# A change to a kernel

A Trainium2 kernel in raw Bass. Each change is traced through the code before it is run; then its result is given, and at the end why.

## The inputs

From the reference program:

~~~python
kernel_name = 'mk_decoder_postln_d1_seqx_r8_9449c5'
~~~

The reference program's inputs, by name, type and shape:

~~~text
x: float32 [32, 64, 128]
ctx_1024: float32 [32, 64, 128]
mask_BxS2_bf1: bool [32, 64]
L0_attn_beta: float32 [16]
L0_attn_Wq: float32 [128, 128]
L0_attn_bq: float32 [128]
L0_attn_Wk: float32 [128, 128]
L0_attn_bk: float32 [128]
L0_attn_Wv: float32 [128, 128]
L0_attn_bv: float32 [128]
L0_attn_Wo: float32 [128, 128]
L0_attn_bo: float32 [128]
L0_xattn_W_q: float32 [128, 128]
L0_xattn_W_kv: float32 [128, 256]
L0_xattn_W_c: float32 [128, 128]
L0_ffn_w_gate: float32 [128, 8]
L0_ffn_c_fc: float32 [8, 128, 384]
L0_ffn_c_proj: float32 [8, 192, 128]
~~~

## The kernel

This version passes the check below. Parts that the changes do not touch are left out, as marked.

~~~python
from contextlib import ExitStack
import numpy as np
import concourse.bass as bass
from concourse import mybir
ALU = mybir.AluOpType
ACT = mybir.ActivationFunctionType
AX = mybir.AxisListType
F32 = mybir.dt.float32
BF16 = mybir.dt.bfloat16
U32 = mybir.dt.uint32
U8 = mybir.dt.uint8
S, B, C = 32, 64, 128
N = S * B
H, D = 16, 8
T = 128
NT = N // T
CT = 4
CH = CT * T
NC = N // CH
G = 4
I = H // G
# ... lines 22 to 27 left out
UW = UT * T
E, K2, CAP = 8, 2, 512
F = 192
FR = F - 128
ROW = C + 2
EPS = 1e-5
SP_SLOTS, POOL_SLOTS = range(0, 4), range(4, J)
YS = 6
UNUSED = 1e6
GROUPS = [(0, 5), (5, 5), (10, 2), (12, 2), (14, 2)]
NG = len(GROUPS)
# ... lines 39 to 51 stand in the diff
HEAD_MAJOR = (8 * (P_ // 64) + P_ % 8) * D + 2 * (P_ % 32 // 8) + P_ % 64 // 32
def constants():
    k = np.zeros((128, K_COLS), np.float32)
    k[:, K_ID:K_ID + 128] = np.eye(128)
    k[:, K_TRI:K_TRI + 128] = np.triu(np.ones((128, 128)), 1)
    s = np.arange(S)
    k[:, K_CAUSAL:K_CAUSAL + S] = (s[None, :] >= (np.arange(128) % S)[:, None])
    w = (1.0 / np.float32(10000.0) ** (np.arange(1, D + 1, 2, dtype=np.float32) / np.float32(D))).astype(np.float32)
    d = HEAD_MAJOR % D
    angle = np.arange(1, B + 1, dtype=np.float32)[None, :] * w[d // 2][:, None]
    sign = np.where(d % 2 == 0, -1.0, 1.0)[:, None]
    scale = 1.0 / np.sqrt(np.float64(D))
    k[:, K_COSQ:K_COSQ + B] = np.cos(angle) * scale
    k[:, K_SINQ:K_SINQ + B] = np.sin(angle) * sign * scale
    k[:, K_COSK:K_COSK + B] = np.cos(angle)
    k[:, K_SINK:K_SINK + B] = np.sin(angle) * sign
    k[:, K_EXP:K_EXP + E] = np.arange(E)
    k[0, K_BASE:K_BASE + E] = N * np.arange(E)
    rest = np.float64(-1e9)
    for r in range(3):
        bits = np.array([rest], np.float32).view(np.uint32) & np.uint32(0xFFFF0000)
        part = bits.view(np.float32)[0]
        for p in (r, 64 + r):
            k[p, K_COEF:K_COEF + 3] = (1.0, part, -part)
        rest -= np.float64(part)
    assert rest == 0
    k[:, K_COEF + 3] = EPS
    k[:, K_EPS4] = 4 * EPS
    k[:, K_SLOT:K_SLOT + J] = (P_[:, None] % 8 == np.arange(J)[None, :])
    dest = (np.arange(NT)[None, :, None] + NT * np.arange(T)[:, None, None] + N * np.arange(K2)[None, None, :])
    blank = np.zeros((128, CT, ROW), np.float32)
    blank.view(np.uint32)[:, :, C] = int(UNUSED)
    return k, dest.astype(np.uint32).reshape(128, NT * K2), blank.reshape(128, CT * ROW)
def decoder_layer(nc, xT_d, ctxT_d, mask_d, maskT_d, cols_d, w1_d, w2_d, wg_d, fc_d, proj_d, const_d, dest_d, blank_d, out):
    with ExitStack() as ctx:
        def sb(name, shape, dt=F32):
            return ctx.enter_context(nc.sbuf_tensor(name, shape, dt))
        def sem(name):
            return ctx.enter_context(nc.semaphore(name))
# ... lines 91 to 94 left out
        x1T = sb("x1T", [128, N])
        w1 = sb("w1", [128, 4, 128])
        w2 = sb("w2", [128, W2_COLS])
# ... lines 98 to 101 left out
        cst = sb("cst", [128, K_COLS])
# ... lines 103 to 125 left out
        stats = sb("stats", [128, 3 * NT, 6])
        mv = sb("mv", [128, 3 * NT, 2])
        lnv = sb("lnv", [128, 3 * NT])
        r0 = sb("r0", [128, 3 * NT])
        r1 = sb("r1", [128, 3 * NT])
        r2 = sb("r2", [128, 3 * NT])
        rstd = sb("rstd", [128, 3 * NT])
        shift = sb("shift", [128, 3 * NT])
# ... lines 134 to 138 left out
        SETS = [[soft[:, n, :] for n in range(4)],
# ... lines 140 to 142 left out
                [x1T[:, n * CH:(n + 1) * CH] for n in range(4)]]
# ... lines 144 to 147 left out
        xrow = early[:, 0:NT * K2 * ROW].rearrange("p (t k n) -> p t k n", t=NT, k=K2)
# ... lines 149 to 153 left out
        et = [wflat[:, e * CT * ROW:(e + 1) * CT * ROW].rearrange("p (j n) -> p j n", j=CT) for e in range(E)]
        YB = E * CT * ROW
        ys = [wflat[:, YB + e * CT * C:YB + (e + 1) * CT * C].rearrange("p (j n) -> p j n", j=CT) for e in range(YS)]
        xeT = [ra[:, 0, :], ra[:, 1, :]]
        sil = [soft[:, 2 * i:2 * i + 2, :] for i in range(2)]
        hid = [work[:, 2 * i:2 * i + 2, :] for i in range(2)]
        vflat = VB[:, :, :, :, :].rearrange("p a x g v -> p (a x g v)")
        Y = [vflat[:, k * NT * C:(k + 1) * NT * C].rearrange("p (t c) -> p t c", c=C) for k in range(2)]
        Z = vflat[:, 2 * NT * C:3 * NT * C].rearrange("p (t c) -> p t c", c=C)
        R = vflat[:, 3 * NT * C:4 * NT * C].rearrange("p (t c) -> p t c", c=C)
        gl = sb("gl", [128, GT, E])
        ge = sb("ge", [128, GT, E])
        top = sb("top", [128, GT, E])
        order = sb("order", [128, GT, E], U32)
        g1 = sb("g1", [128, GT])
        pick = sb("pick", [128, K2, GT, E])
        mem = sb("mem", [128, GT, E], BF16)
        taken = sb("taken", [128, NG, E], BF16)
        base = sb("base", [128, E], BF16)
        pp = sb("pp", [128, K2, GT, E])
        slot = sb("slot", [128, NT, K2], U32)
        PA = ctx.enter_context(nc.psum_tensor("PA", [128, 2, 512], F32))
        PB = ctx.enter_context(nc.psum_tensor("PB", [128, 2, 512], F32))
        PG = ctx.enter_context(nc.psum_tensor("PG", [128, 2, 512], F32))
        P4, P5 = PG[:, 0, :], PG[:, 1, :]
        P6, P7 = (ctx.enter_context(nc.psum_tensor(f"P{i}", [128, 512], F32))[:, :] for i in (6, 7))
        PS2 = [PA, PB]
        ld_x = [sem(f"ld_x{c}") for c in range(NC)]
        ld_wqk, ld_wvo, ld_cst, ld_cols = sem("ld_wqk"), sem("ld_wvo"), sem("ld_cst"), sem("ld_cols")
        ld_ctx, ld_w2, ld_mask, ld_mcol, ld_dest, ld_blank = (
            sem(n) for n in ("ld_ctx", "ld_w2", "ld_mask", "ld_mcol", "ld_dest", "ld_blank"))
        ld_wg, ld_fc, ld_pj, init_d, picks_init = sem("ld_wg"), sem("ld_fc"), sem("ld_pj"), sem("init_d"), sem("picks_init")
        z_wide = [sem(f"z_wide{i}") for i in range(2)]
        z_vb = [sem(f"z_vb{i}") for i in range(2)]
        vn_ones, ones_ready = sem("vn_ones"), sem("ones_ready")
        pe_bias, bias_ready, sc_ready, xb_ready, xb_act = sem("pe_bias"), sem("bias_ready"), sem("sc_ready"), sem("xb_ready"), sem("xb_act")
        rows_ready, mcol_ready = sem("rows_ready"), sem("mcol_ready")
        act_chain, dve_chain, pool_chain = sem("act_chain"), sem("dve_chain"), sem("pool_chain")
        widened_pool = sem("widened_pool")
        widened = [sem(f"widened{i}") for i in range(2)]
        pe_qk, pe_v, pe_s1, pe_pv1, pe_out1, pe_t1 = (sem(n) for n in ("pe_qk", "pe_v", "pe_s1", "pe_pv1", "pe_out1", "pe_t1"))
        sp_abs, sp_lin, sp_exp, sp_ln, sp_c, sp_w, sp_done = (sem(n) for n in ("sp_abs", "sp_lin", "sp_exp", "sp_ln", "sp_c", "sp_w", "sp_done"))
        v_copied = sem("v_copied")
        vb1_in = [sem(f"vb1_in{i}") for i in range(2)]
        vb2_in = [sem(f"vb2_in{i}") for i in range(2)]
        p1_ready, rden1, o_norm1, o_ready1 = sem("p1_ready"), sem("rden1"), sem("o_norm1"), sem("o_ready1")
        mv1, r01, shift1, norm1, x1T_ready = sem("mv1"), sem("r01"), sem("shift1"), sem("norm1"), sem("x1T_ready")
        pe_k, k_evac, k_done, pe_q, q_evac, q_done, pe_q0, q0_mul, q0_done = (
            sem(n) for n in ("pe_k", "k_evac", "k_done", "pe_q", "q_evac", "q_done", "pe_q0", "q0_mul", "q0_done"))
        partner = [sem(f"partner{i}") for i in range(2)]
        pe_s2, max_ready, pe_sub, exp_done, pt_ready, pe_pv2 = (
            sem(n) for n in ("pe_s2", "max_ready", "pe_sub", "exp_done", "pt_ready", "pe_pv2"))
        rden2, o_norm2, o_ready2, pe_out2, mv2, r02, shift2, norm2 = (
            sem(n) for n in ("rden2", "o_norm2", "o_ready2", "pe_out2", "mv2", "r02", "shift2", "norm2"))
        pe_wg, wg_ready, gate_sub, gate_exp, mem_ready, taken_ready, pe_cum, slot_ready = (
            sem(n) for n in ("pe_wg", "wg_ready", "gate_sub", "gate_exp", "mem_ready", "taken_ready", "pe_cum", "slot_ready"))
        scattered, posted = sem("scattered"), sem("posted")
        et_in = [sem(f"et_in{e}") for e in range(E)]
        pe_te, xeT_ready, pe_ga, pe_lin, pe_mix, sil_a, sil_m, hid_ready, rest_ready, pe_y, ys_ready = (
            sem(n) for n in ("pe_te", "xeT_ready", "pe_ga", "pe_lin", "pe_mix", "sil_a", "sil_m", "hid_ready", "rest_ready", "pe_y", "ys_ready"))
        picked = [sem(f"picked{e}") for e in range(E)]
        y_in = [sem(f"y_in{c}") for c in range(NC)]
        mv3, r03, shift3, norm3, last_half = sem("mv3"), sem("r03"), sem("shift3"), sem("norm3"), sem("last_half")
        stored = sem("stored")
        def col(a, b=None):
            return cst[:, a:(a + 1 if b is None else b)]
        ident = cst[:, K_ID:K_ID + 128]
        QK_BANK = [P4, P5, P6, PB[:, 0, :], P4, P5, P6, P7]
        def out1(u):
            return (P4, P5)[u % 2]
        def out2(m, i):
            b, j = divmod(i, 3) if m < 2 else (m % 2, i)
            return PG[:, b, j * (C + E):(j + 1) * (C + E)]
        def cum_psum(m):
            return P6[:, 0:GROUPS[m][1] * E].rearrange("p (t e) -> p t e", e=E)
        def behind(k, off):
            return [m for m, (t0, n) in enumerate(GROUPS) if k == t0 + n - 1 + off]
        pv2 = P7[:, 0:I * G * V9]
        def upper(b):
            return mx2[:, b, :].bitcast(BF16)[:, 1:2 * H:2]
        def rotation(n):
            c, keys = ((0, True), (1, True), (1, False), (2, True), (2, False), (3, True), (3, False))[n]
            if keys:
                return c, keys, ra[:, c, :] if c < 2 else kT2[c]
            return c, keys, ra[:, (c + 1) % 2, :]
        def due(k, off):
            return [(k - off) // CT] if k >= off and (k - off) % CT == 0 and (k - off) // CT < NC else []
        def table(key_col):
            return cst[:, None, key_col:key_col + B].to_broadcast([128, CH // B, B])
# ... lines 243 to 246 left out
        def scatter(pool, m):
            t0, n = GROUPS[m]
            if m == 0:
                pool.wait_ge(init_d, 16 * E)
            pool.wait_ge(slot_ready, m + 1)
            for t in range(t0, t0 + n):
                pool.wait_ge(norm2, t + 1)
                for k in range(K2):
                    pool.indirect_dma_start(out=slots_d, out_offset=bass.IndirectOffsetOnAxis(ap=slot[:, t, k:k + 1], axis=0),
                                            in_=xrow[:, t, k, :], in_offset=None,
# ... lines 257 to 259 left out
        out_banks = [P6, P7, PB[:, 0, :], P5]
        HC = CH // 2
        turn0 = [P4[:, 0:HC], P5[:, 0:HC]]
        gate0 = [PA[:, 0, 0:HC], PB[:, 0, 0:HC]]
        lin0 = [PA[:, 1, 0:HC], P5[:, HC:CH]]
# ... lines 265 to 273 left out
        def _(sp):
# ... lines 275 to 356 left out
            for m, (t0, n) in enumerate(GROUPS):
                sp.wait_ge(norm2, t0 + n)
                for k in range(K2):
                    sp.dma_start(picks_v[k][:, t0:t0 + n, :], xrow[:, t0:t0 + n, k, 0:C]).then_inc(picks_init, 16)
# ... lines 361 to 367 left out
            out_v = out.rearrange("s b n -> (s b) n").rearrange("(t p) n -> p t n", p=T)
# ... lines 369 to 378 left out
        def _(pool):
            chain = [0]
            def link(ins):
                chain[0] += 1
                ins.then_inc(pool_chain, 1)
                pool.wait_ge(pool_chain, chain[0])
# ... lines 385 to 387 left out
            def rotate(n, cos, sin, dst, units=(0, 0, 0)):
# ... lines 389 to 392 left out
                pool.tensor_tensor(by_s(src), by_s(src), table(cos), ALU.mult)
                if units[1] > units[0]:
                    pool.wait_ge(shift1, units[1])
                link(pool.tensor_tensor(by_s(rb[:, s, :]), by_s(rb[:, s, :]), table(sin), ALU.mult))
                if units[2] > units[1]:
                    pool.wait_ge(shift1, units[2])
                return pool.tensor_tensor(dst, src, rb[:, s, :], ALU.add)
# ... lines 400 to 419 left out
            pool.tensor_scalar(mcol[:, :], mcol8[:, :], 1.0, 0.0, ALU.mult, ALU.add).then_inc(mcol_ready, 1)
# ... lines 421 to 437 left out
        def _(act):
            chain = [0]
            def link(ins):
                chain[0] += 1
                ins.then_inc(act_chain, 1)
                act.wait_ge(act_chain, chain[0])
            act.dma_start(cols[:, :], cols_d).then_inc(ld_cols, 16)
            act.dma_start(cst[:, :], const_d).then_inc(ld_cst, 16)
            act.preload_act_table_set("natural_log_exp_and_others")
            act.wait_ge(ld_cols, 16)
            link(act.activation(scol[:, 3:4], cols[:, 0:1], ACT.Exp, scale=-1.0))
            link(act.mul(scol[:, 0:1], scol[:, 3:4], float(D) ** -0.5))
            for r in range(2):
                act.activation(scol[:, 1 + r:2 + r], cols[:, 1 + r:2 + r], ACT.Copy, scale=scol[:, 0:1]).then_inc(sc_ready, 1)
            act.wait_ge(sc_ready, 2)
            def softplus(c, r):
# ... lines 454 to 457 left out
                act.activation(ebuf[n], QK_BANK[n], ACT.Abs, scale=scol[:, 0:1], bias=scol[:, 1 + r:2 + r]).then_inc(sp_abs, 1)
                act.activation(xlin[n], QK_BANK[n], ACT.Identity, scale=scol[:, 0:1], bias=scol[:, 1 + r:2 + r]).then_inc(sp_lin, 1)
                if n == 0:
                    act.wait_ge(pe_bias, 1)
                    act.activation(obias[:, :], PB[:, 1, 0:1], ACT.Identity, bias=cols[:, 3:4]).then_inc(bias_ready, 1)
                act.wait_ge(sp_abs, n + 1)
                act.activation(ebuf[n], ebuf[n], ACT.Exp, scale=-1.0).then_inc(sp_exp, 1)
                act.wait_ge(sp_exp, n + 1)
                act.activation(lbuf[n], ebuf[n], ACT.Ln, bias=1.0).then_inc(sp_ln, 1)
            def v_copy(n, bank):
# ... lines 468 to 474 left out
                act.copy(vn[:, n % 2, :, :, 0:D], bank[:, :].rearrange("p (i h d) -> p i h d", i=CT, h=H)).then_inc(v_copied, 1)
            def norm1_start(u):
# ... lines 477 to 479 left out
                link(act.activation(lnv[:, a:b], mv[:, a:b, 1], ACT.Ln, bias=col(K_COEF + 3)))
                act.activation(r0[:, a:b], lnv[:, a:b], ACT.Exp, scale=-0.5).then_inc(r01, 1)
            def apply1(u):
# ... lines 483 to 485 left out
                for i in range(UT):
                    t = UT * u + i
                    ins = act.activation(x1n[:, u % 2, i, :], out1(u)[:, i * T:(i + 1) * T], ACT.Identity,
                                         scale=rstd[:, t:t + 1], bias=shift[:, t:t + 1])
                ins.then_inc(norm1, 1)
            def x1T_copy(u):
# ... lines 492 to 495 left out
                dst = x1T[:, :].rearrange("p (s b) -> p b s", b=B)[:, u * nb:(u + 1) * nb, :]
                act.copy(dst, P6[:, 0:UW].rearrange("p (b s) -> p b s", s=S)).then_inc(x1T_ready, 1)
            def k_copy(c):
                act.wait_ge(pe_k, c + 1)
                act.wait_ge(sp_done, 4 if c < 2 else 2 * NC)
                act.copy(ra[:, c, :] if c < 2 else kT2[c], (P6 if c == 0 else P7)[:, :]).then_inc(k_evac, 1)
            def q_copy(c):
                act.wait_ge(pe_q, c)
                if c < 3:
                    act.wait_ge(k_done, c)
                else:
                    act.wait_ge(q_done, c - 2)
                act.copy(ra[:, (c + 1) % 2, :], P6[:, :]).then_inc(q_evac, 1)
            def residual_act(c):
                act.wait_ge(bias_ready, 1)
                act.wait_ge(ld_x[c], 16)
                act.activation(xb[:, c * CH:(c + 1) * CH], xT[:, c * CH:(c + 1) * CH], ACT.Identity, bias=obias[:, 0:1]).then_inc(xb_act, 1)
            def mask_rows():
                act.wait_ge(ld_cst, 16)
                act.wait_ge(ld_mask, 16)
                act.activation(nrow[:, :], mask8, ACT.Identity, scale=col(K_COEF + 2), bias=col(K_COEF + 1)).then_inc(rows_ready, 1)
# ... lines 517 to 523 stand in the diff
                softplus(c, 0)
                softplus(c, 1)
                if c == 1:
                    v_copy(1, P7)
                    act.dma_start(ctxT[:, :], ctxT_d).then_inc(ld_ctx, 16)
            act.dma_start(mcol8[:, :], maskT_d).then_inc(ld_mcol, 16)
            act.dma_start(blank[:, :], blank_d).then_inc(ld_blank, 16)
            act.dma_start(dest[:, :, :], dest_d.rearrange("p (t k) -> p t k", k=K2)).then_inc(ld_dest, 16)
            for k in range(2, NU + 5):
                if 5 <= k <= NU + 4:
                    x1T_copy(k - 5)
                if k == 2:
# ... lines 536 to 548 left out
                if k == 2:
                    v_copy(2, P7)
                    residual_act(2)
                    mask_rows()
                if k == 3:
                    residual_act(3)
            def exp2(t):
                act.wait_ge(pe_sub, t + 1)
                if t == 0:
                    act.wait_ge(mcol_ready, 1)
                if t >= 2:
# ... lines 560 to 565 stand in the diff
                act.wait_ge(mv2, t0 + n)
                link(act.activation(lnv[:, a:b], mv[:, a:b, 1], ACT.Ln, bias=col(K_COEF + 3)))
                act.activation(r0[:, a:b], lnv[:, a:b], ACT.Exp, scale=-0.5).then_inc(r02, 1)
            def apply2(m):
                t0, n = GROUPS[m]
# ... lines 571 to 577 stand in the diff
                for i in range(n):
                    t = NT + t0 + i
                    ins = act.activation(ge[:, i, :], gl[:, i, :], ACT.Exp, scale=rstd[:, t:t + 1], accum_out=g1[:, i:i + 1])
# ... lines 581 to 594 stand in the diff
                    act.wait_ge(shift2, m + 1)
                    gate_exp_step(m)
                    apply2(m)
                if k in QUERIES_AT:
                    q_copy(QUERIES_AT.index(k) + 2)
                if k in VALUES_AT:
                    v_copy(NC + 2 + VALUES_AT.index(k), P6)
                if k == 14:
                    act.wait_ge(sp_done, 2 * NC)
                    act.dma_start(fc[:, :, :], fc_d.rearrange("p (e f) -> p e f", e=E)).then_inc(ld_fc, 16)
                if k == 8:
# ... lines 606 to 613 left out
            def xeT_copy0(h):
                act.wait_ge(pe_te, h + 1)
                act.copy(xeT[0][:, half(h)], turn0[h]).then_inc(xeT_ready, 1)
# ... lines 617 to 622 left out
            def xeT_copy(e):
# ... lines 624 to 626 left out
                act.copy(xeT[e % 2], P4[:, :]).then_inc(xeT_ready, 1)
# ... lines 628 to 654 left out
            for c in range(NC + 1):
                if c < NC:
                    a, b = 2 * NT + c * CT, 2 * NT + (c + 1) * CT
                    act.wait_ge(mv3, CT * (c + 1))
                    link(act.activation(lnv[:, a:b], mv[:, a:b, 1], ACT.Ln, bias=col(K_EPS4)))
                    act.activation(r0[:, a:b], lnv[:, a:b], ACT.Exp, scale=-0.5).then_inc(r03, 1)
                if c:
                    act.wait_ge(shift3, c)
                    for t in range((c - 1) * CT, c * CT - (CT // 2 if c == NC else 0)):
                        act.activation(R[:, t, :], Z[:, t, :], ACT.Identity, scale=rstd[:, 2 * NT + t:2 * NT + t + 1],
                                       bias=shift[:, 2 * NT + t:2 * NT + t + 1]).then_inc(norm3, 1)
        @block.tensor
        def _(pe):
# ... lines 668 to 677 left out
            def project_v(n, bank):
                src = xT if n < NC else ctxT
                w = w1[:, 2, :] if n < NC else w2[:, 3 * C:4 * C]
                c = n % NC
                for i in range(CT):
                    t = c * CT + i
                    ins = pe.matmul(bank[:, i * C:(i + 1) * C], src[:, t * T:(t + 1) * T], w, start=True, stop=True)
                ins.then_inc(pe_v, 1)
            def scores1(u):
# ... lines 687 to 695 left out
                for i2 in range(UT):
                    for g in range(G):
                        for r in range(R2):
                            a = (i * UT + i2) * T + g * S
# ... lines 700 to 722 left out
            def project_out1(u):
# ... lines 724 to 733 left out
                for i in range(UT):
                    t = UT * u + i
                    o = out1(u)[:, i * T:(i + 1) * T]
                    pe.matmul(o, OT[:, u % 4, i * T:(i + 1) * T], w1[:, 3, :], start=True, stop=False)
                    ins = pe.matmul(o, xb[:, t * T:(t + 1) * T], ident, start=False, stop=True)
                ins.then_inc(pe_out1, 1)
            def turn1(u):
# ... lines 741 to 745 left out
                for i in range(UT):
                    ins = pe.transpose(P6[:, i * T:(i + 1) * T], x1n[:, u % 2, i, :], ident)
                ins.then_inc(pe_t1, 1)
            def project_k(c):
                if c == 0:
                    pe.wait_ge(ld_w2, 16)
# ... lines 752 to 757 left out
                pe.matmul((P6 if c == 0 else P7)[:, :], w2[:, 2 * C:3 * C], ctxT[:, c * CH:(c + 1) * CH], start=True, stop=True).then_inc(pe_k, 1)
# ... lines 759 to 795 left out
            def project_q0(hf):
# ... lines 797 to 801 left out
                for half in range(2):
                    bank = ((P4, P5), (P6, P7))[hf][half]
                    pe.matmul(bank[:, 0:CH // 2], w2[:, half * C:(half + 1) * C], x1T[:, hf * CH // 2:(hf + 1) * CH // 2],
                              start=True, stop=True).then_inc(pe_q0, 1)
            def project_q(c):
# ... lines 807 to 810 left out
                pe.matmul(P6[:, :], w2[:, 0:C], x1T[:, c * CH:(c + 1) * CH], start=True, stop=True).then_inc(pe_q, 1)
            def scores2(t):
# ... lines 813 to 822 left out
                for r in range(R2):
                    for q in range(2):
                        a = t * T + q * B
# ... lines 826 to 833 left out
                for r in range(R2):
                    for q in range(2):
                        a = i * T + q * B
# ... lines 837 to 856 left out
                for i in range(I):
                    for k in range(2):
                        for g in range(G):
                            h = I * g + i
                            ins = pe.matmul(pv2[32 * g:32 * g + 32, i * G * V9:(i + 1) * G * V9], PT[t % 2][:, h, k, :],
                                            VB[:, b, 2 * i2 + k, :, h * V9:(h + 1) * V9], start=(k == 0), stop=(k == 1))
                ins.then_inc(pe_pv2, 1)
            def gate_weights(n):
                if n == 0:
                    pe.wait_ge(ld_wg, 16)
                    pe.wait_ge(q0_done, 1)
# ... lines 868 to 874 stand in the diff
                if m == 0:
                    pe.wait_ge(wg_ready, 2)
                else:
                    last = m - 1 if m < 3 else m - 2
                    pe.wait_ge(norm2, sum(GROUPS[last]))
                    pe.wait_ge(mem_ready, last + 1)
                for i in range(n):
# ... lines 882 to 888 stand in the diff
                o = cum_psum(m)
                pe.wait_ge(mem_ready, m + 1)
                if m:
                    pe.wait_ge(taken_ready, m)
                    pe.wait_ge(slot_ready, m)
                else:
                    pe.wait_ge(q_evac, NC - 1)
                    pe.wait_ge(v_copied, 2 * NC)
                pe.matmul(o, tri[:, :], mem[:, 0:n, :], start=True, stop=True)
                pe.matmul(o, ones[:, :], base[:, None, :].to_broadcast([128, n, E]), start=False, stop=True, skip_group_check=True)
                for q in range(m):
# ... lines 900 to 903 left out
                ins.then_inc(pe_cum, 1)
# ... lines 905 to 908 left out
            for k in range(NT + 4):
                if 2 <= k <= NT + 1:
                    values2(k - 2)
                for m in behind(k, 3):
                    project_out2(m)
                for m in behind(k, 4):
# ... lines 915 to 927 left out
            def first_turn(h):
                pe.wait_ge(et_in[0], 16)
                for j in range(2):
                    ins = pe.transpose(turn0[h][:, j * T:(j + 1) * T], et[0][:, 2 * h + j, 0:C], ident)
# ... lines 932 to 943 left out
            def first_out(h):
# ... lines 945 to 948 left out
                for j in range(2 * h, 2 * h + 2):
                    o = out_banks[j][:, 0:C]
                    pe.matmul(o, hid[0][:, 0, j * T:(j + 1) * T], pj0[:, 0, :], start=True, stop=False)
                    pe.matmul(o, hid[0][64:128, 1, j * T:(j + 1) * T], pj1[64:128, 0, :], start=False, stop=True).then_inc(pe_y, 1)
            def turn_rows(e):
                pe.wait_ge(et_in[e], 16)
                pe.wait_ge(xeT_ready, through(e - 1))
                for j in range(CT):
                    ins = pe.transpose(P4[:, j * T:(j + 1) * T], et[e][:, j, 0:C], ident)
# ... lines 958 to 974 left out
            def expert_out(e):
                pe.wait_ge(hid_ready, through(e))
                for i in range(0, CT, 2):
                    pair = [(CT * e + i + h, order_of(e)[i + h]) for h in range(2)]
                    for n, j in pair:
                        pe.wait_ge(ys_ready, n - 3)
                        pe.matmul(out_banks[n % 4][:, 0:C], hid[e % 2][:, 0, j * T:(j + 1) * T], pj0[:, e, :], start=True, stop=False)
                    pe.wait_ge(rest_ready, through(e))
                    for n, j in pair:
                        ps = slice(64 * (j // 2), 64 * (j // 2) + 64)
                        pe.matmul(out_banks[n % 4][:, 0:C], hid[e % 2][ps, 1, j % 2 * T:(j % 2 + 1) * T], pj1[ps, e, :],
                                  start=False, stop=True).then_inc(pe_y, 1)
            pe.wait_ge(o_norm2, NT)
            for n in range(WARM, NT * K2 + 1):
                pe.wait_ge(posted, n)
                pe.matmul(P7[:, :], ident, cst[:, 0:512], start=True, stop=True)
            pe.wait_ge(scattered, 16 * NT * K2)
            for _ in range(2):
                pe.matmul(P7[:, :], ident, cst[:, 0:512], start=True, stop=True)
# ... lines 994 to 1010 left out
        def _(dve):
            chain = [0]
            def link(ins):
                chain[0] += 1
                ins.then_inc(dve_chain, 1)
                dve.wait_ge(dve_chain, chain[0])
# ... lines 1017 to 1019 left out
            def one_more(n):
                dve.wait_ge(sp_exp, n + 1)
                ins = dve.tensor_scalar(wbuf[n], ebuf[n], 1.0, -1.0, ALU.add, ALU.add)
                if n < 2:
                    link(ins)
                else:
                    ins.then_inc(sp_c, 1)
            def softplus(n):
# ... lines 1028 to 1030 left out
                link(dve.scalar_tensor_tensor(xlin[n], xlin[n], 0.0, lbuf[n], ALU.max, ALU.add))
# ... lines 1032 to 1039 left out
                else:
                    one_more(n)
                    link(dve.tensor_tensor(wbuf[n], ebuf[n], wbuf[n], ALU.subtract))
                dve.tensor_tensor((qs, ks)[r][c % 2], xlin[n], wbuf[n], ALU.add).then_inc(sp_done, 1)
            def causal(u):
# ... lines 1045 to 1049 left out
                dve.tensor_tensor(P1[u % 2][:, :, :, :, :].rearrange("p r i j s -> p (r i j) s"),
                                  PA[:, :, :].rearrange("p r (a s) -> p (r a) s", s=S),
                                  cst[:, None, K_CAUSAL:K_CAUSAL + S].to_broadcast([128, R2 * UT * J, S]), ALU.mult).then_inc(p1_ready, 1)
            def tail1(u):
# ... lines 1054 to 1057 left out
                for i in range(UT):
                    ins = dve.tensor_tensor(O[:, u % 2, i, :, :, :].rearrange("p g i d -> p i g d"), pv[:, i * I:(i + 1) * I, :, 0:D],
                                            rden[:, u % 2, i * I:(i + 1) * I, :, None].to_broadcast([128, I, G, D]), ALU.mult)
                ins.then_inc(o_norm1, 1)
                dve.wait_ge(o_norm1, u + 1)
                if u >= 4:
                    dve.wait_ge(pe_out1, u - 3)
                dve.transpose(OT[:, u % 4, :], O[:, u % 2, :, :, :, :].rearrange("p t g i d -> p (t g i d)")).then_inc(o_ready1, 1)
            def moments1(u):
                dve.wait_ge(pe_out1, u + 1)
                for i in range(UT):
                    ins = dve.bn_stats(stats[:, UT * u + i, :], out1(u)[:, i * T:(i + 1) * T])
# ... lines 1070 to 1079 stand in the diff
                newton(UT * u, UT * (u + 1)).then_inc(shift1, 1)
            def residual1(c):
                dve.wait_ge(bias_ready, 1)
                dve.wait_ge(ld_x[c], 16)
                dve.tensor_scalar(xb[:, c * CH:(c + 1) * CH], xT[:, c * CH:(c + 1) * CH], obias[:, 0:1], None, ALU.add).then_inc(xb_ready, 1)
            residual1(0)
            residual1(1)
            softplus(0)
            softplus(1)
            one_more(2)
            softplus(2)
# ... lines 1091 to 1108 left out
            dve.tensor_copy(tri[:, :], cst[:, K_TRI:K_TRI + 128]).then_inc(ones_ready, 1)
            dve.tensor_scalar(negI[:, :], ident, -1.0, None, ALU.mult).then_inc(ones_ready, 1)
            dve.tensor_copy(base[:, :], cst[:, K_BASE:K_BASE + E]).then_inc(ones_ready, 1)
            dve.wait_ge(ld_dest, 16)
            dve.tensor_copy(xrow[:, :, :, C].bitcast(U32), dest[:, :, :])
            dve.wait_ge(rows_ready, 1)
            for hf in range(2):
                ba, bb = ((P4, P5), (P6, P7))[hf]
                w = CH // 2
                cos, sin = (cst[:, None, a:a + B].to_broadcast([128, w // B, B]) for a in (K_COSQ, K_SINQ))
                ta, tb = soft[:, 0, hf * w:(hf + 1) * w], soft[:, 1, hf * w:(hf + 1) * w]
                dve.wait_ge(pe_q0, 2 * hf + 1)
                dve.tensor_tensor(by_s(ta), by_s(ba[:, 0:w]), cos, ALU.mult).then_inc(q0_mul, 1)
                dve.wait_ge(pe_q0, 2 * hf + 2)
                dve.tensor_tensor(by_s(tb), by_s(bb[:, 0:w]), sin, ALU.mult).then_inc(q0_mul, 1)
                dve.wait_ge(q0_mul, 2 * hf + 2)
                dve.tensor_tensor(qT2[:, 0, hf * w:(hf + 1) * w], ta, tb, ALU.add).then_inc(q0_done, 1)
            dve.wait_ge(q0_done, 2)
            pv = pv2.rearrange("p (i g v) -> p i g v", i=I, g=G)
            def weight_sums(t):
                dve.wait_ge(pe_pv2, t + 1)
                dve.reciprocal(rden[:, t % 2, 0:I, :], pv[:, :, :, D]).then_inc(rden2, 1)
            def divide(t):
                dve.wait_ge(rden2, t + 1)
                dve.tensor_tensor(O[:, t % 2, 0, :, :, :].rearrange("p g i d -> p i g d"), pv[:, :, :, 0:D],
                                  rden[:, t % 2, 0:I, :, None].to_broadcast([128, I, G, D]), ALU.mult).then_inc(o_norm2, 1)
            def turn_out(t):
                dve.wait_ge(o_norm2, t + 1)
                if t >= 2 * CT:
# ... lines 1138 to 1151 stand in the diff
                b = t % 2
                dve.wait_ge(pe_s2, t + 1)
                if t >= 2:
                    dve.wait_ge(pe_sub, t - 1)
                link(dve.tensor_reduce(mx2[:, b, :], scores_of(t), AX.X, ALU.max))
                dve.tensor_tensor(mlow[:, b, :], mx2[:, b, :], upper(b), ALU.subtract).then_inc(max_ready, 1)
            def turn_probs(t):
                dve.wait_ge(exp_done, t + 1)
                if t >= 2:
                    dve.wait_ge(pe_pv2, t - 1)
                dve.transpose(PT[t % 2][:, :, :, :].rearrange("p h k s -> p (h k s)"), SC[t % 2][:, :, :].rearrange("p h b -> p (h b)")).then_inc(pt_ready, 1)
            def over_e(ap, n):
                return ap[:, 0:n, None].to_broadcast([128, n, E])
# ... lines 1165 to 1171 stand in the diff
                if m:
                    dve.wait_ge(gate_exp, m)
                dve.tensor_tensor(gl[:, 0:n, :], top[:, 0:n, :], top[:, 0:n, 0:1].to_broadcast([128, n, E]), ALU.subtract).then_inc(gate_sub, 1)
                for i in range(n):
                    ins = dve.max_index(order[:, i, :], top[:, i, :], out2(m, i)[:, C:C + E])
                link(ins)
                link(dve.tensor_tensor(pick[:, :, 0:n, :], cst[:, None, None, K_EXP:K_EXP + E].to_broadcast([128, K2, n, E]),
                                       order[:, 0:n, 0:K2].rearrange("p t k -> p k t")[:, :, :, None].to_broadcast([128, K2, n, E]), ALU.is_equal))
                if m:
                    dve.wait_ge(pe_cum, m)
                dve.tensor_tensor(mem[:, 0:n, :], pick[:, 0, 0:n, :], pick[:, 1, 0:n, :], ALU.add).then_inc(mem_ready, 1)
                if m < NG - 1:
                    dve.wait_ge(mem_ready, m + 1)
                    with nc.allow_low_precision("small whole numbers"):
                        dve.tensor_reduce(taken[:, m, :], mem[:, 0:n, :].rearrange("p t e -> p e t"), AX.X, ALU.add).then_inc(taken_ready, 1)
            def route_b(m):
                t0, n = GROUPS[m]
                dve.wait_ge(gate_exp, m + 1)
                w = xrow[:, t0:t0 + n, :, C + 1]
                link(dve.reciprocal(w[:, :, 0], g1[:, 0:n]))
                link(dve.tensor_tensor(w[:, :, 1], w[:, :, 0], ge[:, 0:n, 1], ALU.mult))
            def route_c(m):
                t0, n = GROUPS[m]
                dve.wait_ge(pe_cum, m + 1)
                link(dve.tensor_tensor(pp[:, :, 0:n, :], cum_psum(m)[:, None, :, :].to_broadcast([128, K2, n, E]), pick[:, :, 0:n, :], ALU.mult))
                with nc.allow_low_precision("whole numbers, one of eight not zero"):
                    dve.tensor_reduce(slot[:, t0:t0 + n, :].rearrange("p t k -> p k t"), pp[:, :, 0:n, :], AX.X, ALU.add).then_inc(slot_ready, 1)
# ... lines 1199 to 1205 stand in the diff
                    refine(k)
                if 1 <= k <= NT:
                    turn_probs(k - 1)
                if 2 <= k <= NT + 1:
                    weight_sums(k - 2)
                    divide(k - 2)
                    turn_out(k - 2)
                if k >= NT:
                    refine(k)
                for m in behind(k, 4):
# ... lines 1216 to 1222 stand in the diff
                dve.wait_ge(sil_a, h + 1)
                dve.wait_ge(pe_lin, h + 1)
                dve.scalar_tensor_tensor(hid[0][:, 0, half(h)], sil[0][:, 0, half(h)], 2.0, lin0[h], ALU.mult, ALU.mult).then_inc(hid_ready, 1)
            def rest0(h):
                dve.wait_ge(sil_m, h + 1)
                dve.scalar_tensor_tensor(hid[0][64:128, 1, half(h)], sil[0][64:128, 1, half(h)], 2.0, mix0[h][64:128, :],
                                         ALU.mult, ALU.mult).then_inc(rest_ready, 1)
            def gated(e):
                dve.wait_ge(sil_a, through(e))
                dve.wait_ge(pe_lin, through(e))
                if e >= 2:
                    dve.wait_ge(pe_y, CT * (e - 1))
                dve.scalar_tensor_tensor(hid[e % 2][:, 0, :], sil[e % 2][:, 0, :], 2.0, lin_bank, ALU.mult, ALU.mult).then_inc(hid_ready, 1)
                dve.wait_ge(sil_m, through(e))
                dve.scalar_tensor_tensor(hid[e % 2][:, 1, 0:HC], sil[e % 2][:, 1, 0:HC], 2.0, mix_bank[:, HC:CH],
                                         ALU.mult, ALU.mult).then_inc(rest_ready, 1)
            def weigh(e, i):
                n, j = CT * e + i, order_of(e)[i]
                dve.wait_ge(pe_y, n + 1)
                dve.scalar_tensor_tensor(ys[e % YS][:, j, :], out_banks[n % 4][:, 0:C], et[e][:, j, C + 1:C + 2], et[e][:, j, 0:C],
                                         ALU.mult, ALU.add).then_inc(ys_ready, 1)
# ... lines 1244 to 1256 left out
            for c in range(NC + 1):
                if c < NC:
                    dve.wait_ge(y_in[c], 32)
                    a, b = c * CT, (c + 1) * CT
                    link(dve.tensor_tensor(Z[:, a:b, :], Y[0][:, a:b, :], Y[1][:, a:b, :], ALU.add))
                    for t in range(a, b):
                        ins = dve.bn_stats(stats[:, 2 * NT + t, :], Z[:, t, :])
                    link(ins)
                    for t in range(a, b):
                        dve.bn_aggr(mv[:, 2 * NT + t, :], stats[:, 2 * NT + t, :]).then_inc(mv3, 1)
                if c:
                    dve.wait_ge(r03, c)
                    newton(2 * NT + (c - 1) * CT, 2 * NT + c * CT, 4 * EPS).then_inc(shift3, 1)
            dve.wait_ge(shift3, NC)
            for t in range(NT - CT // 2, NT):
                dve.tensor_scalar(R[:, t, :], Z[:, t, :], mv[:, 2 * NT + t, 0:1], rstd[:, 2 * NT + t:2 * NT + t + 1],
                                  ALU.subtract, ALU.mult).then_inc(last_half, 1)
def _lay_out(i):
    f = lambda n: np.asarray(i[n])
    p, swap = HEAD_MAJOR, HEAD_MAJOR ^ 1
    wq, wkv = f("L0_xattn_W_q"), f("L0_xattn_W_kv")
    wk, wv = wkv[:, :C], wkv[:, C:]
    wc = f("L0_xattn_W_c")
    fc = f("L0_ffn_c_fc")
    fc = np.concatenate([fc[:, :, 0:128], fc[:, :, F:F + 128], fc[:, :, 128:F], fc[:, :, F + 128:]], axis=2)
    k, dest, blank = constants()
    mask = np.ascontiguousarray(f("mask_BxS2_bf1")).view(np.uint8).reshape(N)
    return {
        "xT": np.ascontiguousarray(f("x").transpose(2, 1, 0).reshape(C, N)),
        "ctxT": np.ascontiguousarray(f("ctx_1024").transpose(2, 0, 1).reshape(C, N)),
        "mask": mask.reshape(1, N),
        "maskT": np.ascontiguousarray(mask.reshape(NT, T).T),
# ... lines 1289 to 1295 stand in the diff
        "proj": f("L0_ffn_c_proj"),
        "consts": k, "dest": dest, "blank": blank,
    }
def kernel(**inputs):
    import concourse.bacc as bacc
    from concourse.bass_utils import run_bass_kernel_spmd
    nc = bacc.Bacc("TRN2", target_bir_lowering=False, num_devices=1)
    arrays, args = {}, []
    for name, a in _lay_out(inputs).items():
        a = np.ascontiguousarray(a)
        arrays[f"in_{name}"] = a
        args.append(nc.dram_tensor(f"in_{name}", a.shape, mybir.dt.from_np(a.dtype), kind="ExternalInput").ap())
# ... lines 1308 to 1311 left out
~~~

## The check

Each version is built for the chip and then run in the instruction-level simulator with its race detector on. The run must end, and the outputs must be finite and agree with the reference within bounds. A version can fail by a data race, a semaphore race, a deadlock, NaN or inf, wrong values, a read of memory that it has not written, or a refusal by the build. The simulator fills memory that was never written with NaN and refuses most reads of bytes that still belong to an earlier tile.

## Change 1, to the kernel above

~~~diff
--- before.py
+++ after.py
@@ -39,13 +39,13 @@
 GT = max(n for _, n in GROUPS)
 WARM = NT * K2 - 9
 QUERIES_AT, VALUES_AT = (2, 5), (1, 4)
-K_ID, K_TRI, K_CAUSAL = 0, C + E, C + E + 128
+K_ID, K_TRI, K_CAUSAL = 0, C, C + 128
 K_COSQ, K_SINQ, K_COSK, K_SINK = (K_CAUSAL + S + B * i for i in range(4))
 K_EXP = K_SINK + B
 K_BASE, K_COEF = K_EXP + E, K_EXP + 2 * E
 K_SLOT = K_COEF + 4
-W_OUT, W_OUTT, W_CENTRE = 4 * C, 5 * C + E, 6 * C + E
-W2_COLS = 7 * C + E
+W_OUTT, W_CENTRE, W_OUT = 4 * C, 5 * C, 6 * C + E
+W2_LOADED, W2_COLS = 6 * C, 7 * C + 2 * E
 K_EPS4 = K_SLOT + J
 K_COLS = K_EPS4 + 4
 P_ = np.arange(C)
@@ -517,7 +517,7 @@
             softplus(0, 0)
             softplus(0, 1)
             v_copy(0, P7)
-            act.dma_start(w2[:, :], w2_d).then_inc(ld_w2, 16)
+            act.dma_start(w2[:, 0:W2_LOADED], w2_d).then_inc(ld_w2, 16)
             act.dma_start(wg[:, :], wg_d).then_inc(ld_wg, 16)
             act.dma_start(mask8, mask_d.to_broadcast([128, N])).then_inc(ld_mask, 16)
             for c in range(1, NC):
@@ -560,6 +560,12 @@
                     act.wait_ge(pt_ready, t - 1)
                 act.activation(SC[t % 2][:, :, :], PS2[t % 2][:, :, :].rearrange("p a (h b) -> p (a h) b", b=B), ACT.Exp,
                                scale=mcol[:, t:t + 1]).then_inc(exp_done, 1)
+            def squares2(m):
+                t0, n = GROUPS[m]
+                act.wait_ge(pe_out2, t0 + n)
+                for i in range(n):
+                    act.activation(xrow[:, t0 + i, 0, 0:C], out2(m, i)[:, 0:C], ACT.Square, scale=float(C) ** -0.5,
+                                   accum_out=mv[:, NT + t0 + i, 1:2]).then_inc(mv2, 1)
             def norm2_start(m):
                 t0, n = GROUPS[m]
                 a, b = NT + t0, NT + t0 + n
@@ -571,7 +577,7 @@
                 for i in range(n):
                     t = NT + t0 + i
                     act.activation(xrow[:, t0 + i, :, 0:C], out2(m, i)[:, None, 0:C].to_broadcast([128, K2, C]), ACT.Identity,
-                                   scale=rstd[:, t:t + 1], bias=shift[:, t:t + 1]).then_inc(norm2, 1)
+                                   scale=rstd[:, t:t + 1]).then_inc(norm2, 1)
             def gate_exp_step(m):
                 t0, n = GROUPS[m]
                 act.wait_ge(gate_sub, m + 1)
@@ -581,14 +587,18 @@
                 ins.then_inc(gate_exp, 1)
             def wg_copy(n):
                 act.wait_ge(pe_wg, n + 1)
-                dst = (cst[:, K_ID + C:K_ID + C + E], w2[:, W_OUT + C:W_OUT + C + E])[n]
-                act.copy(dst, P5[:, n * E:(n + 1) * E]).then_inc(wg_ready, 1)
+                if n == 0:
+                    act.copy(w2[:, W_CENTRE + C:W_CENTRE + C + E], P5[:, 0:E]).then_inc(wg_ready, 1)
+                else:
+                    act.copy(w2[:, W_OUT:W_OUT + C + E], P5[:, E:E + C + E]).then_inc(wg_ready, 1)
             q_copy(1)
             for k in range(NT + 4):
-                for m in behind(k, 4):
-                    norm2_start(m)
+                for m in behind(k, 3):
+                    squares2(m)
                 if k < NT:
                     exp2(k)
+                for m in behind(k, 3):
+                    norm2_start(m)
                 if k < 2:
                     wg_copy(k)
                 for m in behind(k, 4):
@@ -868,7 +878,7 @@
                     pe.matmul(P5[:, 0:E], w2[:, W_CENTRE:W_CENTRE + C], wg[:, :], start=True, stop=True).then_inc(pe_wg, 1)
                 else:
                     pe.wait_ge(wg_ready, 1)
-                    pe.matmul(P5[:, E:2 * E], w2[:, W_OUTT:W_OUTT + C], cst[:, K_ID + C:K_ID + C + E], start=True, stop=True).then_inc(pe_wg, 1)
+                    pe.matmul(P5[:, E:E + C + E], w2[:, W_OUTT:W_OUTT + C], w2[:, W_CENTRE:W_CENTRE + C + E], start=True, stop=True).then_inc(pe_wg, 1)
             def project_out2(m):
                 t0, n = GROUPS[m]
                 pe.wait_ge(o_ready2, t0 + n)
@@ -882,7 +892,7 @@
                     t = t0 + i
                     o = out2(m, i)
                     pe.matmul(o, OT[:, (t // 2) % 4, (t % 2) * T:(t % 2 + 1) * T], w2[:, W_OUT:W_OUT + C + E], start=True, stop=False)
-                    ins = pe.matmul(o, x1T[:, t * T:(t + 1) * T], cst[:, K_ID:K_ID + C + E], start=False, stop=True)
+                    ins = pe.matmul(o, x1T[:, t * T:(t + 1) * T], w2[:, W_CENTRE:W_CENTRE + C + E], start=False, stop=True)
                 ins.then_inc(pe_out2, n)
             def count(m):
                 n = GROUPS[m][1]
@@ -1070,10 +1080,12 @@
                 link(ins)
                 for i in range(UT):
                     dve.bn_aggr(mv[:, UT * u + i, :], stats[:, UT * u + i, :]).then_inc(mv1, 1)
-            def newton(a, b, eps=EPS):
+            def root(a, b, eps=EPS):
                 link(dve.scalar_tensor_tensor(r1[:, a:b], mv[:, a:b, 1], eps, r0[:, a:b], ALU.add, ALU.mult))
                 link(dve.scalar_tensor_tensor(r1[:, a:b], r1[:, a:b], -0.5, r0[:, a:b], ALU.mult, ALU.mult))
-                link(dve.scalar_tensor_tensor(rstd[:, a:b], r1[:, a:b], 1.5, r0[:, a:b], ALU.add, ALU.mult))
+                return dve.scalar_tensor_tensor(rstd[:, a:b], r1[:, a:b], 1.5, r0[:, a:b], ALU.add, ALU.mult)
+            def newton(a, b, eps=EPS):
+                link(root(a, b, eps))
                 return dve.scalar_tensor_tensor(shift[:, a:b], mv[:, a:b, 0], -1.0, rstd[:, a:b], ALU.mult, ALU.mult)
             def newton1(u):
                 dve.wait_ge(r01, u + 1)
@@ -1138,14 +1150,6 @@
                     dve.wait_ge(pe_out2, t - 2 * CT + 1)
                 dve.transpose(OT[:, (t // 2) % 4, (t % 2) * T:(t % 2 + 1) * T],
                               O[:, t % 2, 0, :, :, :].rearrange("p g i d -> p (g i d)")).then_inc(o_ready2, 1)
-            def moments2(m):
-                t0, n = GROUPS[m]
-                dve.wait_ge(pe_out2, t0 + n)
-                for i in range(n):
-                    ins = dve.bn_stats(stats[:, NT + t0 + i, :], out2(m, i)[:, 0:C])
-                link(ins)
-                for i in range(n):
-                    dve.bn_aggr(mv[:, NT + t0 + i, :], stats[:, NT + t0 + i, :]).then_inc(mv2, 1)
             def scores_of(t):
                 return PS2[t % 2][:, :, :].rearrange("p a (h b) -> p (a h) b", b=B)
             def maxima(t):
@@ -1165,7 +1169,8 @@
             def const_e(a, n):
                 return cst[:, None, a:a + E].to_broadcast([128, n, E])
             def route_a(m):
-                n = GROUPS[m][1]
+                t0, n = GROUPS[m]
+                dve.wait_ge(pe_out2, t0 + n)
                 for i in range(n):
                     ins = dve.max(top[:, i, :], out2(m, i)[:, C:C + E])
                 link(ins)
@@ -1199,7 +1204,7 @@
             def refine(k):
                 for m in behind(k, 4):
                     dve.wait_ge(r02, m + 1)
-                    newton(NT + GROUPS[m][0], NT + sum(GROUPS[m])).then_inc(shift2, 1)
+                    root(NT + GROUPS[m][0], NT + sum(GROUPS[m])).then_inc(shift2, 1)
             for k in range(NT + 4):
                 if k < NT:
                     maxima(k)
@@ -1216,7 +1221,6 @@
                     route_b(m)
                     route_c(m)
                 for m in behind(k, 3):
-                    moments2(m)
                     route_a(m)
             dve.wait_ge(pe_pv2, NT)
             def gated0(h):
@@ -1289,7 +1293,7 @@
         "cols": np.stack([np.repeat(f("L0_attn_beta"), D)[p], f("L0_attn_bq")[p], f("L0_attn_bk")[p], f("L0_attn_bo"), f("L0_attn_bv")],
                          axis=1),
         "w1": np.concatenate([f("L0_attn_Wq").T[:, p], f("L0_attn_Wk").T[:, p], f("L0_attn_Wv").T, f("L0_attn_Wo").T], axis=1),
-        "w2": np.concatenate([wq[:, p], wq[:, swap], wk[:, p], wv, wc, np.zeros((C, E), np.float32), wc.T,
+        "w2": np.concatenate([wq[:, p], wq[:, swap], wk[:, p], wv, wc.T,
                               np.eye(C, dtype=np.float32) - np.float32(1.0 / C)], axis=1),
         "wg": f("L0_ffn_w_gate"),
         "fc": np.ascontiguousarray(fc.transpose(1, 0, 2).reshape(C, E * 2 * F)),
~~~

### Trace

1. The diff, hunk by hunk.
- Constants: `K_TRI` moves from 136 to 128, `K_CAUSAL` to 256. `W_OUTT`=512, `W_CENTRE`=640, `W_OUT`=776, `W2_LOADED`=768, `W2_COLS`=912.
- The `w2` load covers columns 0:768 only.
- New ScalarE `squares2`: reads `out2` in PG, writes `xrow[..,0,0:C]` and `mv[:,NT+t,1]`, increments `mv2`.
- `apply2` drops `bias=shift`.
- `wg_copy` writes `w2[:,768:776]` and `w2[:,776:912]` from P5.
- ScalarE loop: `squares2` and `norm2_start` at offset 3.
- `gate_weights(1)` writes `P5[:,8:144]`; `project_out2` takes `w2[:,640:776]` in place of `cst`.
- `newton` is split into `root`; `refine` calls `root`.
- `moments2` is removed; `route_a` gains `wait_ge(pe_out2, t0 + n)`.
- The host `w2` loses `wc` and the zero block.

2. Layout. The host array holds wq, wq swapped, wk, wv, `wc.T` and the centring matrix: 6×128 = 768 columns, equal to `W2_LOADED`. `wc.T` sits at 512 and the centring matrix at 640, matching the constants. Columns 768:776 come from `wg_copy(0)`, read by `gate_weights(1)` after `wait_ge(wg_ready, 1)`. Columns 776:912 come from `wg_copy(1)`, read by `project_out2(0)` after `wait_ge(wg_ready, 2)`. `K_COLS` shrinks by 8 to 256+32+256+16+4+J+4, which stays above the 512 columns read by the warm-up matmuls.

3. Values. With M = I − 1/C, `gate_weights(0)` gives M·wg. `gate_weights(1)` gives (`wc.T`)ᵀ·[M, M·wg] = [wc·M, wc·M·wg], 136 columns. `project_out2` sums O·wc·M + x1·M, the centred row, and the gate columns equal the old ones. `Square` with scale C^-0.5 accumulates Σx²/C, the variance of a centred row. The shift is then zero, so `apply2` needs only `rstd`. `shift[:,16:32]` is no longer written, and no printed line reads it. The arithmetic agrees with the old path.

4. P5 during `gate_weights`. `P5[:,8:144]` stays inside the 512 columns of the bank. The read of `P5[:,0:8]` by `wg_copy(0)` precedes the second matmul through `wg_ready` ≥ 1. `project_out2(0)` writes PG after `wg_ready` ≥ 2. The `q0_done` ≥ 1 wait covers the rotation's reads of P4 and P5, since the add follows `q0_mul` ≥ 2.

5. Loop positions. Groups end at tiles 4, 9, 11, 13, 15, so `behind(k,3)` fires at k = 7, 12, 14, 16, 18 and `behind(k,4)` one trip later. `out2(0,i)`: tiles 0–2 in PG bank 0, tiles 3–4 in bank 1, each 136 columns wide. Group 1 is the same; groups 2, 3, 4 use banks 0, 1, 0. `mv2` reaches 5, 10, 12, 14, 16, which is what `norm2_start` waits for with `t0 + n`. That wait also orders the accumulator write before the `Ln` read.

6. Deadlock? At k=7 ScalarE waits `pe_out2` ≥ 5 before `exp2(7)`. TensorE at k=7 runs `values2(5)` and then `project_out2(0)`. These need `pt_ready` for tile 5 (from `exp2(5)`, already issued) and `o_ready2` ≥ 5 (VectorE `turn_out(4)` at k=6). None of this needs `exp2(7)` in the printed lines. The placing of `scores2` (lines 915–927) is left out. For m=4 at k=18, `norm2` ≥ 12 came at k=15. No cycle shows.

7. Waits removed with `moments2`. It held `wait_ge(pe_out2, t0+n)`, now restored in `route_a`. It also produced `mv2` from VectorE after `bn_stats`, which kept ScalarE off PG until VectorE had begun on it.

8. Who touches PG after `pe_out2`? ScalarE `squares2(m)` waits only `pe_out2` ≥ t0+n and reads `out2(m,i)[:,0:C]`. VectorE `route_a(m)` waits the same count and reads `out2(m,i)[:,C:C+E]` with `max`, then again with `max_index`. For m=0, i=0: ScalarE reads bank 0 columns 0:128, VectorE reads bank 0 columns 128:136, both on all 128 partitions.

9. Does anything order the two? Before `route_a(0)` at k=7, VectorE waits `exp_done` ≥ 7 in `turn_probs(6)`; that is `exp2(6)` at ScalarE's k=6, before `squares2(0)`. `weight_sums(5)` waits on TensorE's `values2(5)`, which precedes `project_out2(0)`. ScalarE before `squares2(0)` has waited at most `pt_ready` ≥ 5 in `exp2(6)`, earlier than `route_a(0)`. For m≥1, `wait_ge(gate_exp, m)` refers to the previous group, and it comes after the `max` reads. So both engines are released by one increment and read the same bank × quadrant unordered, for every group.

10. Was the old pair ordered? `apply2(m)` waited `shift2` ≥ m+1, which `refine` increments at k+1, after `route_a`'s `link(ins)` on `max_index` completed. That chain still covers `apply2` but not `squares2`. The Trainium skill, "PSUM — Partial Sum Buffer", states that two different engines on one bank × quadrant collide, ScalarE read against VectorE read included, even at disjoint columns. This is a bank conflict first met at k=7.

11. `xrow` as scratch. `xrow` is a view of `early`; the other users of `early` (lines 144–153) are left out. The first write moves one trip earlier, from k=8 to k=7, behind `pe_out2` ≥ 5. The `Square` writes columns 0:128 only, apart from VectorE's columns C and C+1. `apply2` overwrites them after `mv2`, `r02` and `shift2`, so that write-after-write is ordered.

12. `mv[:,16+t,1]` is read by `root` after `r02`, which follows `mv2`. `mv[:,16+t,0]` is unwritten and `root` does not read it. PG reuse by `project_out2(m)` waits `norm2`, which follows `squares2` on ScalarE through the same chain. `rstd` for `gate_exp_step` is behind `shift2`, now attached to the `rstd` write itself.

13. Legality. The `Square` reads PSUM and writes fp32 SBUF with a [128,1] accumulator, the same form as `gate_exp_step`'s `accum_out`. The function table is placed by the build; the Trainium skill does not say that `Square` belongs to the preloaded set.

14. Weighing. Layout, values and counts close. The unordered ScalarE and VectorE reads of PG are present on every schedule, starting with group 0, and rank first. The earlier `xrow` write is only a possible second fault. The forecast is a PSUM bank conflict reported by the race detector; a pass would need the detector to accept two readers on disjoint columns of one bank.

Verdict before the run: it fails with a data race (chance of passing: 36 in 100).

### Result

The version failed with a data race.

~~~text
PsumBankConflict: PSUM bank conflict (core 0): Activation READ(PG) and the earlier DVE READ(PG) both use PSUM bank 4, partitions 0-31, and nothing orders them: the earlier instruction is DVE instruction #190 and engine Activation is only synchronized with DVE instructions through #181.
Prior Instruction I-3255 : DVE Max out=[dt.float32@top_set+16:[[40, 128], [1, 8]]] in=[dt.float32@PG_set+400:[[1024, 128], [1, 8]]] 
Current Instruction I-860 : ACT Activation wait:S[pe_out2]>=5 out=[dt.float32@early_set:[[4160, 128], [1, 128]], dt.float32@mv_set+33:[[96, 128], [1, 1]]] in=[dt.float32@PG_set:[[1024, 128], [1, 128]], 0, 0.08838834764831845, 0] func=ActivationFunctionType.Square  update:S[mv2]++1
~~~

## Trying a fix

Steps 8 to 10 found this fault. The Activation READ(PG) is the `Square` of `squares2(0)`, released by `pe_out2` >= 5. The prior DVE READ(PG), instruction #190, is the `max` of `route_a(0)`; +400 is column 128 of tile 2. `mv2` can order them.

~~~diff
--- before.py
+++ after.py
@@ -1172,4 +1172,5 @@
                 t0, n = GROUPS[m]
                 dve.wait_ge(pe_out2, t0 + n)
+                dve.wait_ge(mv2, t0 + n)
                 for i in range(n):
                     ins = dve.max(top[:, i, :], out2(m, i)[:, C:C + E])
~~~

Each `Square` raises `mv2` once, so `t0 + n` covers every PG read of `squares2(m)` before the first `max`. Those squares stand before `exp2(k)` and need nothing that VectorE does after `route_a(m)`, so no cycle appears. `apply2(m)` remains behind `shift2`, after `max_index`. Group 3 uses bank 1 while group 2 uses bank 0. The main remaining risk is the earlier `xrow` write into `early`, whose other users are left out. Chance of passing: 84 in 100.

The patched version passed the check.

The simulator run confirms that ordering the squares before the `max` clears the conflict, with no deadlock and no fault from the earlier `xrow` write; the patched version was not run on a chip. It cures the fault and gives up the overlap of the two engines' PG reads. `squares2` waiting on `mem_ready` is another place, not run. "before `exp2(k)`" fails for groups 3 and 4, at k = 16 and 18, where no `exp2` runs.

## Why change 1 failed

The rule comes from the Trainium skill, "PSUM — Partial Sum Buffer": two engines on one bank × quadrant collide, readers included, whatever the columns.

The `max` reads also stand in the passing kernel. There the statistics came from `moments2` on VectorE's own queue, and ScalarE's `apply2` waited on `shift2`, incremented after `route_a`.

On a chip, an overlap raises `PSUM_COLLISION` and the readers mostly get wrong data, by that page.

The trace in hindsight. Steps 8 to 10 decided it, and they hold on the deciding point. The result settles step 14's doubt: the detector refuses disjoint columns of one bank.

Step 9's "at most `pt_ready` ≥ 5" stops short: the `pe_out2` ≥ 5 wait also carries `o_ready2` ≥ 5 from `project_out2(0)`, which is `turn_out(4)` at k=6. Counting back in the printed VectorE loop from the `max` of tile 2 as #190, that is the #181 of the message, still before the `max` reads. Step 11's "first write" holds only for columns 0:128, since VectorE copies `dest` into column C of `xrow` before the loop.

Step 6, and with it the fix's "no cycle appears", rested on the left-out placing of `scores2`, step 11 on the left-out users of `early`, and step 13 on unknown table placing. The patched version leaves `squares2` at offset 3, with its `xrow` write behind `pe_out2` as in the failing version, and passed: neither a deadlock nor a second fault from that write showed in the simulator. `Square` built and ran.

To carry over. When a PSUM read moves to another engine, list every engine that touches that bank × quadrant between the producing matmul and the bank's reuse, and find the semaphore wait, or chain of waits, that orders each pair of accesses by different engines. A shared wait on the producer does not order two readers, even at disjoint columns.
